# A change to a kernel

A Trainium2 kernel in raw Bass. Each change is traced through the code before it is run; then its result is given, and at the end why.

## The inputs

The reference program's inputs, by name, type and shape:

~~~text
x: float32 [32, 128, 2048]
itok_B_1_7: int32 [32]
itok_B_1_14: int32 [32]
L0_cond_weight: float32 [2048, 2048]
L0_cond_bias: float32 [2048]
L0_cond_lora_a_weights: float32 [8, 16, 2048]
L0_cond_lora_b_weights: float32 [8, 2048, 16]
L0_cond_scaling_factors: float32 [8]
L1_cond_weight: float32 [16, 2048, 2048]
~~~

## The kernel

This version passes the check below. Parts that the changes do not touch are left out, as marked.

~~~python
from contextlib import ExitStack
import concourse.bass as bass
from concourse import mybir
F32 = mybir.dt.float32
F32R = mybir.dt.float32r
I32 = mybir.dt.int32
ALU = mybir.AluOpType
P = 128
NB = 32
T = 16
HT = 8
G = 4
NG = 2
NQ = 8
NA = 8
RANK = 16
NW = 16
C1 = 4
PART = (1, 0, 3, 2)
NU = 8
K = 7
NRAW = 8
NS = 6
NOST = 4
IDS = 5 * NB + 3
STEP = 2048.0
WARM = 10
MM = 0.2267
STEP_US = 48 * MM
LEAD = 13.0
XS_AHEAD = 6.0
X_ROLE = {"b11": (0, 0), "b12": (0, 1), "b21": (1, 0), "b22": (1, 1)}
W_ROLE = {"a11": (0, 0), "a12": (0, 1), "a21": (1, 0), "a22": (1, 1)}
X_PLAIN = (("x", 0, 0), ("x", 1, 0), ("x", 0, 0), ("t", 0), ("x", 1, 1), ("x", 1, 1), ("t", 1))
X_ADDED = {2: (0, 1), 3: (1, 1), 4: (0, 1), 6: (1, 0)}
X_SAVED = {2: 0, 3: 1}
W_PLAIN = (("w", 0, 0), ("w", 0, 1), ("s", 0), ("s", 1), ("s", 2), ("s", 3), ("w", 1, 1))
UNIT = (1, 0, -1, 0, 1, 0, 1)
ORDER = [(0, 0), (0, 1), (1, 0), (1, 1)] + [(g, n) for g in range(NG) for n in range(2, K)]
GRP, NUM = zip(*ORDER)
POS = {gn: q for q, gn in enumerate(ORDER)}
SLOT = ({"X": 0, "Y": 1, "Q": 2, "Z": 1}, {"P": 1, "X": 2, "Y": 2, "Q": 0, "Z": 1})
TARGET = (("X", "Y", "Q", "X", "X", "Z", "X"), ("P", "Y", "Q", "X", "X", "Z", "X"))
STORES = {(0, "Y"): 1, (1, "P"): 2, (0, "Z"): 3, (1, "Z"): 4, (0, "X"): 1, (1, "Q"): 2, (1, "Y"): 1, (0, "Q"): 2, (1, "X"): 3}
FREE_BEHIND = {(1, "P"): (0, "Y"), (0, "Q"): (1, "Y"), (1, "Q"): (0, "X"), (0, "Z"): (1, "P"), (1, "Z"): (0, "Z")}
HOME = {"Y": (0, 0), "Z": (0, 1), "X": (1, 0), "Q": (1, 1)}
MADE_OF = ((1, 0), (1, 1), (0, 0), (0, 1))
MADE = ((1, "m1", 0), (2, "m2", 3))
MADE_AT = (10.0, 22.0, 34.0, 46.0, 58.0, 70.0, 130.0, 146.0)
ADD_FROM = (116.0, 196.0, 396.0)
ADD_EVERY = (10.0, 10.0, 8.0)
class Eight:
    t = ("b11", "b21", "b11", "b21", "b12", "b22", "b12", "b22")
    w = ("a11", "a12", "a21", "a22", "a11", "a12", "a21", "a22")
    blk = (None, 0, None, 2, None, 1, None, 3)
    new_t = (0, 1, 4, 5)
    fresh = (0, 2, 4, 6)
    turn = (0, 2, 4, 6)
    first = (1, 3, 5, 7)
    last = {0: 1, 2: 3, 1: 5, 3: 7}
    x_need = ("b11", "b21", "b12", "b22")
    x_done = (("b11", 0), ("b21", 1), ("b12", 4), ("b22", 5))
    w_need = ("a11", "a12", "a21", "a22")
    w_done = (("a11", 4), ("a12", 5), ("a21", 6), ("a22", 7))
class Seven:
    t = ("b11", "b21", "b11", "b11", "b12", "b22", "b21")
    w = ("a11", "a12", "a11", "a21", "a11", "a12", "a22")
    blk = (0, 0, 1, 3, 3, 1, 2)
    new_t = (0, 1, 2, 3, 4, 5, 6)
    fresh = (0, 1, 3)
    turn = (0, 1, 2, 3, 4, 5, 6)
    first = (0, 2, 3, 6)
    last = {0: 1, 1: 5, 3: 4, 2: 6}
    x_need = ("b11", "b12", "b22", "b21")
    x_done = (("b11", 3), ("b12", 4), ("b22", 5), ("b21", 6))
    w_need = ("a21", "a22", "a11", "a12")
    w_done = (("a21", 3), ("a11", 4), ("a12", 5), ("a22", 6))
PLAIN = (0,)
FORM = [Eight if q in PLAIN else Seven for q in range(NG * K)]
STEPS = [(q, i) for q in range(NG * K) for i in range(len(FORM[q].t))]
NSTEP = len(STEPS)
BEGIN = [STEPS.index((q, 0)) for q in range(NG * K)]
TILES = [(role, h) for role in FORM[POS[0, 2]].w_need for h in range(2)]
def last_step(q, blk):
    return BEGIN[q] + FORM[q].last[blk]
def evicts(s):
    q, i = STEPS[s]
    return FORM[q].blk[i] is not None
def place_steps():
    sets, x_slot, x_step, prior_ev, prior_x = [], [], [], [], []
    side = slot = 1
    for s, (q, i) in enumerate(STEPS):
        form = FORM[q]
        side ^= i in form.turn
        sets.append(side)
        before = [u for u in range(s) if sets[u] == side]
        prior_ev.append(before[-1] if i in form.turn and before else None)
        if i in form.new_t:
            slot ^= 1
            x_slot.append(slot)
            x_step.append(s)
            users = [u for u in range(s) if x_slot[u] == slot]
            prior_x.append(users[-1] if users else None)
        else:
            x_slot.append(x_slot[s - 2])
            x_step.append(x_step[s - 2])
            prior_x.append(None)
    if sets[-1] == 0:
        sets = [1 - k for k in sets]
    if x_slot[-1] == 0:
        x_slot = [1 - k for k in x_slot]
    return sets, x_slot, x_step, prior_ev, prior_x
SETS, X_SLOT, X_STEP, PRIOR_EV, PRIOR_X = place_steps()
def place_tiles(needs, dones):
    slots, freed = [dict(zip(needs[0], range(4)))], [{}]
    for q in range(1, NG * K):
        was = dones[q - 1]
        slots.append({role: slots[-1][old] for role, (old, _) in zip(needs[q], was)})
        freed.append({role: (old, BEGIN[q - 1] + i) for role, (old, i) in zip(needs[q], was)})
    return slots, freed
XS, X_FREED = place_tiles([f.x_need for f in FORM], [f.x_done for f in FORM])
WS, W_FREED = place_tiles([f.w_need for f in FORM], [f.w_done for f in FORM])
def plan_blocks():
    blocks = []
    for s in range(NSTEP):
        for ot in range(4):
            blocks.append(("W", s, ot))
            if (s, ot) == (NSTEP - 5, 3):
                blocks += [("LA", 0, 0), ("LA", 0, 1)]
            if s == NSTEP - 1 and ot in (0, 1):
                blocks += [("LB", 0, 4 * ot + i) for i in range(4)]
    late = {0: {(1, 1): [8, 9], (1, 2): [10], (2, 0): [11], (2, 1): [12], (3, 0): [13], (3, 1): [14], (4, 0): [15]},
            2: {(1, 2): [8], (2, 2): [9], (3, 2): [10], (4, 1): [11], (4, 2): [12], (5, 2): [13], (6, 2): [14],
                (7, 2): [15]}}
    for q in range(NQ):
        for kc in range(C1):
            for u in range(NU):
                for j in range(3):
                    blocks.append(("S", q, kc, u, j))
                    if q == kc == 0:
                        blocks += [("LB", 0, ot) for ot in late[0].get((u, j), [])]
                    if q + 1 == NQ:
                        continue
                    if kc == 0 and (u, j) in (((0, 2), (5, 2)) if q else ((2, 2), (6, 2))):
                        blocks.append(("LA", q + 1, u // 4))
                    if kc == 1 and j == 2:
                        blocks.append(("LB", q + 1, u))
                    if kc == 2:
                        blocks += [("LB", q + 1, ot) for ot in late[2].get((u, j), [])]
    return blocks
def cost_of(b):
    if b[0] == "S":
        return (12 if b[4] == 0 else 6) * MM
    return {"W": 12 * MM, "LA": 2.1, "LB": 0.24}[b[0]]
def program(nc, xt, x1, a0, w0, w1, bt, bias, ids, scal, eye, out):
    blocks = plan_blocks()
    at = {b: n for n, b in enumerate(blocks)}
    ts, te, now = [], [], 0.0
    for b in blocks:
        ts.append(now)
        now += cost_of(b)
        te.append(now)
    end1 = te[at["W", NSTEP - 1, 3]]
    def t_of(s):
        if s < 0:
            return s * STEP_US
        return ts[at["W", s, 0]] if s < NSTEP else end1 + (s - NSTEP) * STEP_US
    def ev_key(s, ot):
        return te[at["W", s, ot if s == NSTEP - 1 else 3]] + 0.4 + 0.1 * ot
    def made_key(p):
        return MADE_AT[p]
    def add_key(n, p):
        return ADD_FROM[n - 1] + ADD_EVERY[n - 1] * p
    def s_slot(b):
        return (3 * b[3] + b[4]) % NS
    def yadd_key(q, ot):
        key = te[at["LB", q, ot]] + 0.3
        if q == 0 and ot >= HT:
            key = max(key, end1 + (7.4 if ot < 12 else 17.0) + 0.2 * ot)
        return key
    def first_free(n):
        if n < 4:
            return max(s for s in range(NSTEP) if X_SLOT[s] == n // 2)
        return max(w for w in range(2 * NSTEP) if w % 3 == n - 4) // 2
    splits = []
    for s, (q, i) in enumerate(STEPS):
        for h in range(2):
            key = t_of(s) + (24 * h - 48) * MM + (3.2 if FORM[q] is Seven and (i, h) == (4, 0) else 0.25)
            splits.append((key - (6.0 if s == 0 else 0.0), "W", (s, h)))
        if X_STEP[s] == s:
            for c in range(2):
                splits.append((t_of(s - 1) + 0.2 + 1.6 * c - (6.0 if s == 0 else 0.0), "T", (s, c)))
    weights = [b for b in blocks if b[0] == "S"]
    for n, b in enumerate(weights):
        if n >= NS:
            m = n - NS
            prior = weights[m + 1] if b[4] == 1 else weights[m]
            free = te[at[prior]]
        else:
            free = te[at["W", first_free(n), 3]]
        key = end1 + 0.2 + 1.5 * (n - 2) if 2 <= n < NS else free + 0.2
        splits.append((max(key, ts[at[b]] - LEAD), "S", b[1:]))
    for q in range(NQ):
        for b in range(G):
            for half in range(2):
                if q == 0 and half == 0:
                    key = te[at["LB", 0, 7]] + 3.2 + 1.2 * b
                elif q == 0:
                    for part in range(2):
                        key = yadd_key(0, 11 + 4 * part) + 1.0 + 1.0 * b
                        splits.append((key, "Y", (0, 1, b, part)))
                    continue
                else:
                    key = te[at["S", q - 1, C1 - 1, 7 if half else 3, 2]] + (1.0 if half else 0.5) + 4.0 * b
                splits.append((key, "Y", (q, half, b, 2)))
        for half in range(2):
            for pair in range(2):
                if q == 0:
                    key = t_of(NSTEP - 2) + 3.0 + pair if half == 0 else te[at["LB", 0, 7]] + 5.0 + 3.6 * pair
                elif half == 0:
                    key = ts[at["S", q - 1, 1, 0, 0]] - 10.0 + 4.0 * pair
                else:
                    key = te[at["LB", q, 7]] + 0.5 + 2.0 * pair
                splits.append((key, "BS", (q, half, pair)))
    splits.sort(key=lambda t: (t[0], t[1], t[2]))
    number = {(kind, *index): n for n, (_, kind, index) in enumerate(splits)}
    split_key = {(kind, *index): key for key, kind, index in splits}
    def lo_key(*what):
        return split_key[what] + 1.2
    loads = []
    for q in range(NG * K):
        n = NUM[q]
        for role in X_ROLE:
            for c in range(2):
                if q == 0:
                    key = -30.0 + {"b11": 1.5, "b21": 6.0, "b12": 16.0, "b22": 18.0}[role] + 1.2 * c
                else:
                    key = lo_key("T", X_FREED[q][role][1], c) + 1.5
                loads.append((key, "x", (q, role, c)))
                if n in X_SAVED:
                    loads.append((key + 22.0, "xsave", (q, role, c)))
        for role in W_ROLE:
            for h in range(2):
                if q == 0:
                    key = -30.0 + {"a11": 1.0, "a12": 4.0, "a21": 10.0, "a22": 13.0}[role] + 1.2 * h
                else:
                    key = lo_key("W", W_FREED[q][role][1], h) + 1.5
                loads.append((key, "w", (q, role, h)))
    for p in range(8):
        for i in range(4):
            loads.append((made_key(p) - 12.0 + 0.1 * i, "made", (p, i)))
        for n in range(2):
            loads.append((made_key(p) + 3.0 + 3.0 * n, "keep", (p, n)))
            loads.append((add_key(n + 1, 0) - 44.0 + 4.0 * p, "base", (n + 1, p)))
    tile_no = [None] * NRAW
    free_at = []
    for role in ("a21", "a11", "a12", "a22"):
        for h in range(2):
            step = BEGIN[-1] + dict(FORM[-1].w_done)[role]
            free_at.append((WS[NG * K - 1][role] * 2 + h, lo_key("W", step, h) + 1.0, ("W", step, h)))
    free_at = {k: (key, what) for k, key, what in free_at}
    raw_user = {k: what for k, (_, what) in free_at.items()}
    free_at = {k: key for k, (key, _) in free_at.items()}
    raw_of, raw_prior, raw_fill, fills = {}, {}, {}, [0] * NRAW
    for key, kind, index in splits:
        if kind not in ("S", "BS"):
            continue
        what = (kind, *index)
        k = min(free_at, key=lambda i: free_at[i])
        raw_of[what], raw_prior[what] = k, raw_user[k]
        fills[k] += 32 if kind == "BS" else 16
        raw_fill[what] = fills[k]
        loads.append((free_at[k], "raw", what))
        raw_user[k], free_at[k] = what, key + 1.5
    adds, sums = [], []
    for q in range(NG * K):
        n, s0 = NUM[q], BEGIN[q]
        for role in ("a11", "a22"):
            for h in range(2):
                if UNIT[n]:
                    if q == 0:
                        key = {"a11": -28.0, "a22": 0.0}[role] + 4.0 * h
                    else:
                        key = lo_key("W", W_FREED[q][role][1], h) + 11.0
                    adds.append((key, "unit", (q, role, h)))
        if n in X_ADDED:
            for role in X_ROLE:
                for c in range(2):
                    adds.append((lo_key("T", X_FREED[q][role][1], c) + 10.5, "acc", (q, role, c)))
        if FORM[q] is Eight:
            continue
        for h in range(2):
            adds.append((t_of(s0 - 2 + h) + 0.3, "s1", (q, h)))
            adds.append((t_of(s0 + h) + 0.3, "s2", (q, h)))
            adds.append((t_of(s0 + 2) + 0.3 + 2.5 * h, "s4", (q, h)))
            adds.append((t_of(s0 + 3) + 0.3 + 2.5 * h, "s3", (q, h)))
        for c in range(2):
            sums.append((t_of(s0 - 1) + 6.0 + 0.1 * c, "t3", (q, c)))
            sums.append((t_of(s0 - 1) + 8.3 if c == 0 else t_of(s0) + 6.5, "t2", (q, c)))
            sums.append((t_of(s0) + 8.0 + 0.1 * c, "t4", (q, c)))
            sums.append((t_of(s0 + 1) + 8.0 + 0.1 * c, "t1", (q, c)))
    for g in range(NG):
        q3 = POS[g, 3]
        z_at = {0: (q3, 3), 1: (q3 + 1, 2), 3: (q3 + 1, 3), 2: (q3 + 1, 4)}
        if FORM[q3] is Eight:
            z_at = {0: (q3, 4), 2: (q3, 6), 1: (q3, 7), 3: (q3 + 1, 2)}
        w_at = {0: (q3 + 2, 2), 2: (q3 + 2, 3), 3: (q3 + 2, 4), 1: (q3 + 3, 2)}
        for blk in range(4):
            for oh in range(2):
                for name, (q, i) in (("z", z_at[blk]), ("w", w_at[blk])):
                    sums.append((t_of(BEGIN[q] + i) + 8.3 + 0.1 * oh, name, (g, blk, oh)))
    for p in range(8):
        for n in range(2):
            adds.append((made_key(p) + 3.0 * n, MADE[n][1], (p,)))
        for n in range(1, 4):
            adds.append((add_key(n, p), "more", (n, p)))
    for key, kind, index in splits:
        if kind == "S" and index[2] // 2 == PART[index[1]]:
            adds.append((key - 1.0, "eye", index))
    adds.sort(key=lambda t: (t[0], t[1], t[2]))
    pool_no, count = {}, 0
    for _, kind, index in adds:
        if kind not in ("acc", "more"):
            count += 1
            pool_no[(kind, *index)] = count
    sums.sort()
    sum_no = {(kind, *index): i + 1 for i, (_, kind, index) in enumerate(sums)}
    fast, slow = [], []
    for s, (q, i) in enumerate(STEPS):
        if evicts(s):
            for ot in range(4):
                (fast if NUM[q] in (0, 2) and i in FORM[q].first else slow).append((ev_key(s, ot), s, ot))
    fast.sort()
    slow.sort()
    ev_no = {(s, ot): i + 1 for rows in (fast, slow) for i, (_, s, ot) in enumerate(rows)}
    by_copy = {(s, ot) for _, s, ot in fast}
    def out_no(q, kc, b):
        return (q * C1 + kc) * G + b
    for g in range(NG):
        for name, n in (("Y", 1), ("Z", 5), ("X", 6), ("Q", 4)):
            for blk in range(4):
                key = ev_key(last_step(POS[g, n], blk), 3) + 1.2
                if name == "Q":
                    key = max(k for k, kind, index in sums if kind == "w" and index[:2] == (g, blk)) + 3.0
                if name == "Z":
                    key = t_of(BEGIN[POS[g, 6]]) + (3.0 + 5.0 * blk if g == 0 else 1.5 * (0, 2, 3, 1)[blk] - 7.0)
                if (g, name) == (0, "X") and blk:
                    key = t_of(BEGIN[POS[1, 2]]) + {1: 5.0, 3: 16.0, 2: 30.0}[blk]
                loads.append((key, "store", (g, name, blk)))
    for blk in range(4):
        loads.append((ev_key(last_step(POS[1, 0], blk), 3) + 6.0, "store", (1, "P", blk)))
        loads.append((t_of(BEGIN[POS[1, 3]] + (-1, 1, 5, 2)[blk]), "back", (blk,)))
    la_key = ev_key(last_step(NG * K - 2, 2), 3) + 6.0
    for q in range(NQ):
        if q == 0:
            loads += [(la_key + kh, "la", (0, kh)) for kh in range(2)]
            for b in range(G):
                loads.append((la_key - XS_AHEAD, "xs", (0, 0, b)))
                loads.append((t_of(BEGIN[-1]) - 3.0, "xs", (0, 1, b)))
                loads.append((t_of(BEGIN[-1] + 3) + 5.0, "y", (0, 0, 2, b)))
                loads.append((ev_key(NSTEP - 2, 3) + 7.0, "y", (0, 1, 0, b)))
                loads.append((ev_key(NSTEP - 1, 3) + 3.0, "y", (0, 1, 1, b)))
        else:
            begin = ts[at["S", q - 1, 0, 0, 0]]
            first = te[at["LA", q - 1, 0]] + 45.0 if q > 1 else te[at["LA", 0, 0]] + 6.0
# ... lines 366 to 383 left out
    loads.sort(key=lambda t: (t[0], t[1], t[2]))
    with ExitStack() as ctx:
        def sem(name):
            return ctx.enter_context(nc.semaphore(name))
        def sb(name, shape, dt=F32, where=ctx):
            return where.enter_context(nc.sbuf_tensor(name, shape, dt))
# ... lines 390 to 427 left out
        bank = [ctx.enter_context(nc.psum_tensor(f"acc{i}", [P, 512], F32)) for i in range(8)]
# ... lines 429 to 452 left out
        s_lo = sem("s_lo")
        s_mm = sem("s_mm")
        s_copy = sem("s_copy")
        s_ev = sem("s_ev")
# ... lines 457 to 464 left out
        w_sums = nc.dram_tensor("w_sums", (4, 2, 2, 2, P, 1024), F32).ap()
        x_sums = nc.dram_tensor("x_sums", (NG, 2, 2, 2, 2, P, 1024), F32).ap()
        x_part = nc.dram_tensor("x_part", (4, P, 2048), F32).ap()
        y0 = nc.dram_tensor("y0", (NB, 2, P, 1024), F32).ap()
# ... lines 469 to 479 left out
        def x_tile(q, role, c):
            return xb[:, XS[q][role], c, :]
        def w_tile(q, role, h):
            return wb[:, WS[q][role], h, :]
        def x_ready(eng, q, role, c):
            if (q, role) in added_no:
                eng.wait_ge(s_xa[XS[q][role]][c], added_no[q, role])
            else:
                eng.wait_ge(s_xb[XS[q][role]][c], 16 * (q + 1))
        def x_saved(eng, q, role, c):
            if (q, role) in saved_no:
                eng.wait_ge(s_xv[XS[q][role]][c], saved_no[q, role])
        def w_loaded(eng, q, role, h):
            eng.wait_ge(s_wb[WS[q][role]][h], 16 * (q + 1))
        def w_ready(eng, q, role, h):
            if ("unit", q, role, h) in pool_no:
                eng.wait_ge(s_pool, pool_no["unit", q, role, h])
            else:
                w_loaded(eng, q, role, h)
        def ev_done(eng, s, ot):
            eng.wait_ge(s_copy if (s, ot) in by_copy else s_ev, ev_no[s, ot])
        def stored(eng, g, name, blk):
            eng.wait_ge(s_y0[SLOT[g][name]][blk], 16 * STORES[g, name])
        def free_slot(eng, g, name, blk):
            if (g, name) in FREE_BEHIND:
                stored(eng, *FREE_BEHIND[g, name], blk)
        def blk_view(slot, blk):
            return acc[:, slot, blk, :].rearrange("p (b m) -> p b m", b=G)
        def tile_view(slot, blk, ot):
            return blk_view(slot, blk)[:, :, P * ot:P * ot + P]
        def made_tile(p, i):
            c = (4 * (p % 2) + i) * 1024
            return acc[:, 2].rearrange("p k n -> p (k n)")[:, c:c + 1024]
        def made_loaded(eng, p, i):
            eng.wait_ge(s_ml[p % 2][i], 16 * (p // 2 + 1))
        def made_kept(eng, p, n):
            eng.wait_ge(s_mv[p % 2][n], 16 * (p // 2 + 1))
        def sum_stored(eng, n, p):
            if n == 0:
                made_kept(eng, p, 0)
            else:
                eng.wait_ge(s_more[p], 16 * n)
        def w_part(big_o, big_k, p):
            role, h = TILES[p]
            o, k = W_ROLE[role]
            return w0[2 * big_o + o, 2 * big_k + k, h]
        def w_sum(n, p):
            role, h = TILES[p]
            o, k = W_ROLE[role]
            return w_sums[n, o, k, h]
        def bank_at(s, ot):
            return bank[4 * SETS[s] + ot]
        def by_batch(t):
            return t[:].rearrange("p (b n) -> p b n", b=G)
        def lb_bank(q, ot):
            if ot < 8:
                return ot % 4
            return 4 + (ot % 4 if q else ot % 3)
        def la_bank(q):
            return bank[7] if q else bank[3]
        def acca_of(q, b):
            return la_bank(q)[32 * b:32 * b + 32, P * b:P * b + P]
        def s_bank(kc, b):
            return bank[4 * (kc % 2) + b]
        def x_half(q, kh, b):
            return ystage[:, 1, b, :] if (q, kh) == (0, 1) else xst[:, b, :]
        def load_order(eng, what, q):
            top = (NB, NW, NA, 2)[what]
            lo, hi = (G * q, G * q + G) if what < 3 else (q, q + 1)
            _, values = nc.values_load_multi_w_load_instructions(
                order_i[0:1, what, lo:hi], engines=[eng.engine], min_val=0, max_val=top - 1)
            return values
        def load_flags(eng, what, top):
            _, values = nc.values_load_multi_w_load_instructions(
                order_i[0:1, what, 0:NQ], engines=[eng.engine], min_val=0, max_val=top)
            return values
# ... lines 556 to 574 left out
        scalar_tasks, vector_tasks = [], []
        for n, (key, kind, index) in enumerate(splits):
            scalar_tasks.append((key, "hi", n, index))
            vector_tasks.append((key + 1.2, "lo", n, index))
        for key, s, ot in fast:
            scalar_tasks.append((key, "ev", 0, (s, ot)))
        for key, s, ot in slow:
            vector_tasks.append((key, "ev", 0, (s, ot)))
        for key, kind, index in sums:
            vector_tasks.append((key, kind, 0, index))
        vector_tasks.append((4.0, "order", 0, ()))
# ... lines 586 to 594 left out
        scalar_tasks.sort(key=lambda t: (t[0], t[2], t[1], t[3]))
        vector_tasks.sort(key=lambda t: (t[0], t[2], t[1], t[3]))
# ... lines 597 to 608 left out
        def _(eng):
            registers = {}
            def order(what, q):
                if (what, q) not in registers:
                    registers.pop((what, q - 3), None)
                    registers[what, q] = load_order(eng, what, q)
                return registers[what, q]
# ... lines 616 to 632 left out
            def save_x(q, role, c):
                k, j = X_ROLE[role]
                x_ready(eng, q, role, c)
                eng.dma_start(x_sums[GRP[q], X_SAVED[NUM[q]], k, j, c], x_tile(q, role, c))\
                    .then_inc(s_xv[XS[q][role]][c], 16)
# ... lines 638 to 650 left out
            def load_made(p, i):
                if p >= 2:
                    eng.wait_ge(s_pool, pool_no[MADE[i // 2][1], p - 2])
                    if i in (1, 2):
                        made_kept(eng, p - 2, i - 1)
                eng.dma_start(made_tile(p, i), w_part(*MADE_OF[i], p)).then_inc(s_ml[p % 2][i], 16)
            def keep_made(p, n):
                tile, kind, what = MADE[n]
                eng.wait_ge(s_pool, pool_no[kind, p])
                eng.dma_start(w_sum(what, p), made_tile(p, tile)).then_inc(s_mv[p % 2][n], 16)
            def base_sum(n, p):
                eng.dma_start(w_sum(n, p), w_part(0, 0, p)).then_inc(s_base[n - 1], 16)
# ... lines 663 to 681 left out
            def part_back(blk):
                stored(eng, 0, "Q", blk)
                stored(eng, 1, "P", blk)
                eng.dma_start(acc[:, SLOT[1]["X"], blk, :], x_part[blk]).then_inc(s_back[blk], 16)
            def y0_stored(slot, blks=range(4)):
                for blk in blks:
                    eng.wait_ge(s_y0[slot][blk], 16 * (2, 4, 3)[slot])
# ... lines 689 to 705 left out
            for key, kind, index in loads:
# ... lines 707 to 709 left out
                if kind == "x":
                    if index[:2] != (0, "b11"):
                        load_x(*index)
                elif kind == "xsave":
# ... lines 714 to 720 left out
                elif kind == "base":
                    base_sum(*index)
                elif kind == "store":
                    store_y0(*index)
                elif kind == "back":
                    part_back(*index)
                elif kind == "raw":
                    load_raw(index)
                elif kind == "la":
                    q, kh = index
                    if q == 0:
                        y0_stored(1, (2,))
                    else:
                        eng.wait_ge(s_mm, at["LA", q - 1, kh] + 1)
                    for b in range(G):
                        src = a0[bass.ds(order(2, q)[b], 1), b % 2, kh].rearrange("a p n -> (a p) n")
                        eng.dma_start(la_s[:, kh, b, :], src).then_inc(s_la[kh], 16)
                elif kind == "xs":
                    q, kh, b = index
                    if (q, kh, b) == (0, 1, 0):
                        y0_stored(0, (2, 3))
                    elif (q, kh, b) == (0, 0, 0):
                        y0_stored(1, (0, 1))
                    elif kh and q:
                        eng.wait_ge(s_mm, at["LA", q, 0] + 1)
                    elif q:
                        eng.wait_ge(s_mm, at["LA", q - 1, 1] + 1)
                    src = xt[bass.ds(order(0, q)[b], 1), kh].rearrange("a p n -> (a p) n")
                    eng.dma_start(x_half(q, kh, b), src).then_inc(s_xs[kh], 16)
                elif kind == "y":
                    q, half, part, b = index
                    cols = slice(0, 1024) if part == 2 else slice(512 * part, 512 * part + 512)
                    if q:
                        for p in (0, 1) if (q, half) == (1, 1) else (2,):
                            eng.wait_ge(s_lo, number["Y", q - 1, half, b, p] + 1)
                    elif b == 0 and half == 0:
                        y0_stored(0)
                        y0_stored(1)
                        for blk in range(4):
                            stored(eng, 0, "Q", blk)
                    elif b == 0:
                        if part == 0:
                            eng.wait_ge(s_mm, at["LA", 0, 1] + 1)
                        y0_stored(2, (2 * part, 2 * part + 1))
                    done = s_ys[2 if part == 1 else half]
                    src = y0[bass.ds(order(0, q)[b], 1), half].rearrange("a p n -> (a p) n")
                    eng.dma_start(ystage[:, half, b, cols], src[:, cols]).then_inc(done, 16)
                elif kind == "out":
                    q, kc, b = index
                    i = out_no(q, kc, b)
                    batch = order(0, q)[b]
                    eng.wait_ge(s_ev1, i + 1)
                    dst = out[bass.ds(batch, 1), :, PART[kc] * 512:PART[kc] * 512 + 512]
                    eng.dma_start(dst.rearrange("a p n -> (a p) n"), ost[:, i % NOST, :]).then_inc(s_out[i % NOST], 16)
                else:
                    eng.dma_start(scal_s[:], scal).then_inc(s_const, 16)
                    eng.dma_start(bias_s[:], bias).then_inc(s_const, 16)
            for k in range(NOST):
                eng.wait_ge(s_out[k], 16 * (NB * C1 // NOST))
        @block.gpsimd
        def _(eng):
            eng.memset(tiny[:, 0:1], 0.0).then_inc(s_ones, 1)
            eng.memset(ones, 1.0).then_inc(s_ones, 1)
            eng.wait_ge(s_eye, 16)
            def beside(eng, s):
                if s in before_ev:
                    eng.wait_ge(*before_ev[s])
                eng.wait_ge(s_mm, at["W", s, 3] + 1)
            for key, kind, index in adds:
                if kind == "acc":
                    q, role, c = index
                    k, j = X_ROLE[role]
                    big_k, big_j = X_ADDED[NUM[q]]
                    eng.wait_ge(s_xb[XS[q][role]][c], 16 * (q + 1))
                    eng.dma_start(x_tile(q, role, c), x1[GRP[q], 2 * big_k + k, 2 * big_j + j, c],
                                  accum_op=ALU.add).then_inc(s_xa[XS[q][role]][c], 16)
                    continue
                if kind == "more":
                    n, p = index
                    if n == 3:
                        made_kept(eng, p, 1)
                    else:
                        eng.wait_ge(s_base[n - 1], 128)
                    if n > 1:
                        eng.wait_ge(s_more[p], 16 * (n - 1))
                    if n != 2:
                        made_kept(eng, p, 0)
                    eng.dma_start(w_sum(n, p), w_part(1, 0, p) if n == 2 else w_sum(0, p), accum_op=ALU.add,
                                  max_dma_last_dim=4096).then_inc(s_more[p], 16)
                    continue
                if kind == "unit":
                    q, role, h = index
                    w_loaded(eng, q, role, h)
                    v = w_tile(q, role, h).rearrange("p (s n) -> p s n", s=2)[:, :, 256 * h:256 * h + P]
                    ins = eng.tensor_tensor(v, v, eye_s[:], ALU.add if UNIT[NUM[q]] > 0 else ALU.subtract)
                elif kind == "s1":
                    q, h = index
                    beside(eng, BEGIN[q] - 3 + h)
                    w_loaded(eng, q, "a21", h)
                    w_ready(eng, q, "a22", h)
                    a21, a22 = w_tile(q, "a21", h), w_tile(q, "a22", h)
                    ins = eng.tensor_tensor(a21, a21, a22, ALU.add)
                elif kind == "s2":
                    q, h = index
                    beside(eng, BEGIN[q] - 1 + h)
                    eng.wait_ge(s_lo, number["W", BEGIN[q], h] + 1)
                    eng.wait_ge(s_pool, pool_no["s1", q, h])
                    s1, a11 = w_tile(q, "a21", h), w_tile(q, "a11", h)
                    ins = eng.tensor_tensor(a11, s1, a11, ALU.subtract)
                elif kind == "s4":
                    q, h = index
                    beside(eng, BEGIN[q] + 1)
                    eng.wait_ge(s_lo, number["W", BEGIN[q] + 1, h] + 1)
                    eng.wait_ge(s_pool, pool_no["s2", q, h])
                    s2, a12 = w_tile(q, "a11", h), w_tile(q, "a12", h)
                    ins = eng.tensor_tensor(a12, a12, s2, ALU.subtract)
                elif kind == "s3":
                    q, h = index
                    beside(eng, BEGIN[q] + 2)
                    eng.wait_ge(s_lo, number["W", BEGIN[q] + 2, h] + 1)
                    eng.wait_ge(s_pool, pool_no["s4", q, h])
                    s2, a22 = w_tile(q, "a11", h), w_tile(q, "a22", h)
                    ins = eng.tensor_tensor(s2, a22, s2, ALU.subtract)
                elif kind in ("m1", "m2"):
                    p, = index
                    i = 0 if kind == "m1" else 2
                    made_loaded(eng, p, i)
                    made_loaded(eng, p, i + 1)
                    ins = eng.tensor_tensor(made_tile(p, 1 if i == 0 else 2), made_tile(p, i), made_tile(p, i + 1),
                                            ALU.subtract)
                else:
                    q, kc, u, j = index
                    what = ("S", q, kc, u, j)
                    eng.wait_ge(s_raw[raw_of[what]], raw_fill[what])
                    t, c = raw[:, raw_of[what], :], 2 * u % 4
                    for s2 in range(2):
                        v = t[:, 512 * s2 + P * (c + s2):512 * s2 + P * (c + s2) + P]
                        ins = eng.tensor_tensor(v, v, eye_s[:, 0], ALU.add)
                ins.then_inc(s_pool, 1)
        @block.scalar
        def _(eng):
            for c in range(2):
                eng.dma_start(x_tile(0, "b11", c), x1[0, 0, 0, c]).then_inc(s_xb[0][c], 16)
            eng.wait_ge(s_ones, 1)
            eng.copy(tiny[:, 1:2], tiny[:, 0:1])
            for key, what, n, index in scalar_tasks:
                if what == "ev1":
                    q, kc, b = index
                    if n >= NOST:
                        eng.wait_ge(s_out[n % NOST], 16 * (n // NOST))
                    eng.wait_ge(s_mm, at["S", q, kc, NU - 1, max(0, b - 1)] + 1)
                    eng.copy(ost[:, n % NOST, :], s_bank(kc, b)[:]).then_inc(s_ev1, 1)
                    continue
                if what == "ev":
                    s, ot = index
# ... lines 876 to 879 left out
                    free_slot(eng, g, name, blk)
                    eng.wait_ge(s_mm, at["W", s, ot] + 1)
                    eng.copy(tile_view(slot, blk, ot), by_batch(bank_at(s, ot))).then_inc(s_copy, 1)
                    continue
                kind = splits[n][1]
                if kind == "W":
                    s, h = index
# ... lines 887 to 889 left out
                    else:
                        eng.wait_ge(s_pool, pool_no[("s2", "s1", "s3", "s4")[i - 2], q, h])
                    tile = 2 * s + h - 3
                    if tile >= 0:
                        eng.wait_ge(s_mm, at["W", tile // 2, 2 * (tile % 2) + 1] + 1)
                elif kind == "T":
                    s, c = index
# ... lines 897 to 899 left out
                    else:
                        eng.wait_ge(s_sum, sum_no[{2: "t2", 3: "t1", 4: "t3", 6: "t4"}[i], q, c])
                    if PRIOR_X[s] is not None:
                        eng.wait_ge(s_mm, at["W", PRIOR_X[s], 3] + 1)
                elif kind == "Y":
                    q, half, b, part = index
                    last_ot = HT * half + (3 if part == 0 else 7)
                    eng.wait_ge(s_ya, T * q + last_ot + 1)
                    if q:
                        eng.wait_ge(s_mm, at["S", q - 1, C1 - 1, 7 if half else 3, 2] + 1)
                    elif half:
                        for blk in range(4):
# ... lines 912 to 914 left out
                elif kind == "BS":
                    q, half, two = index
                    if half:
                        eng.wait_ge(s_mm, at["LB", q, 7] + 1)
                    elif q:
                        eng.wait_ge(s_mm, at["LB", q - 1, 15] + 1)
                    else:
                        for blk in range(4):
# ... lines 923 to 927 left out
                    ins.then_inc(s_hi, 1)
                    continue
                else:
                    q, kc, u, j = index
# ... lines 932 to 937 left out
                    if m >= 0:
                        eng.wait_ge(s_mm, at[weights[m + 1] if j == 1 else weights[m]] + 1)
                    else:
                        eng.wait_ge(s_mm, at["W", first_free(m + NS), 3] + 1)
                src, hi, _ = split_views(kind, index)
                eng.copy(hi, src).then_inc(s_hi, 1)
        @block.vector
        def _(eng):
# ... lines 946 to 969 left out
            for key, what, n, index in vector_tasks:
                if what == "order":
# ... lines 972 to 979 left out
                    eng.tensor_tensor(order_i[:, 3, 0:NQ], quads[:, :, 2], quads[:, :, 3], ALU.not_equal)\
                        .then_inc(s_order, 1)
                    continue
                if what == "mask":
                    eng.wait_ge(s_const, 32)
# ... lines 985 to 992 left out
                    eng.wait_ge(s_mask, 3)
                    continue
                if what in ("t1", "t2", "t3", "t4"):
                    q, c = index
                    b11, b12, b21, b22 = (x_tile(q, role, c) for role in X_ROLE)
                    if what == "t3":
                        x_saved(eng, q, "b12", c)
                        x_ready(eng, q, "b12", c)
                        x_ready(eng, q, "b22", c)
                        ins = eng.tensor_tensor(b12, b22, b12, ALU.subtract)
                    elif what == "t2":
                        eng.wait_ge(s_lo, number["T", BEGIN[q], c] + 1)
                        eng.wait_ge(s_sum, sum_no["t3", q, c])
                        x_saved(eng, q, "b11", c)
                        ins = eng.tensor_tensor(b11, b11, b12, ALU.add)
                    elif what == "t4":
                        eng.wait_ge(s_lo, number["T", BEGIN[q] + 1, c] + 1)
                        eng.wait_ge(s_sum, sum_no["t2", q, c])
                        x_saved(eng, q, "b21", c)
                        ins = eng.tensor_tensor(b21, b21, b11, ALU.subtract)
                    else:
                        eng.wait_ge(s_lo, number["T", BEGIN[q] + 2, c] + 1)
                        eng.wait_ge(s_sum, sum_no["t4", q, c])
                        ins = eng.tensor_tensor(b11, b22, b11, ALU.subtract)
                    ins.then_inc(s_sum, 1)
                    continue
                if what in ("z", "w"):
                    g, blk, oh = index
# ... lines 1021 to 1029 left out
                    else:
                        eng.wait_ge(s_sum, sum_no["z", g, blk, oh])
                        eng.tensor_tensor(q, x, q, ALU.add).then_inc(s_sum, 1)
                    continue
                if what == "low":
                    q, = index
                    eng.wait_ge(s_mm, at["LA", q, 1] + 1)
                    if q:
                        eng.wait_ge(s_mm, at["LB", q - 1, T - 1] + 1)
                    for b in range(G):
                        rows, cols = slice(32 * b, 32 * b + 32), slice(P * b, P * b + P)
# ... lines 1041 to 1050 left out
                    ins.then_inc(s_low, 1)
                    continue
                if what == "yadd":
                    q, ot = index
                    eng.wait_ge(s_mm, at["LB", q, ot] + 1)
                    half = ot // HT
                    if q == 0 and ot >= 12:
# ... lines 1058 to 1061 left out
                    eng.scalar_tensor_tensor(out=v, in0=by_batch(bank[lb_bank(q, ot)]), scalar=bias_s[:, ot:ot + 1],
                                             in1=v, op0=ALU.add, op1=ALU.add).then_inc(s_ya, 1)
                    continue
                if what == "ev":
                    s, ot = index
# ... lines 1067 to 1089 left out
                    else:
                        ev_done(eng, BEGIN[q] + {1: 0, 4: 3, 5: 2}[i], ot)
                    eng.wait_ge(s_mm, at["W", s, ot] + 1)
                    got = by_batch(bank_at(s, ot))
                    if k == 5 and opens:
# ... lines 1095 to 1100 left out
                    ins.then_inc(s_ev, 1)
                    continue
                kind = splits[n][1]
                eng.wait_ge(s_hi, n + 1)
                if kind == "BS":
                    _, two = index[1:]
                    src = raw[0:2 * RANK, raw_of[(kind,) + index], :]
                    eng.tensor_tensor(bs[64:96, two, :], src, bs[0:32, two, :], ALU.subtract).then_inc(s_lo, 1)
                    continue
                src, hi, lo = split_views(kind, index)
                eng.tensor_tensor(lo, src, hi, ALU.subtract).then_inc(s_lo, 1)
        @block.tensor
        def _(eng):
# ... lines 1114 to 1123 left out
            for blk in blocks:
                if blk[0] == "W":
# ... lines 1126 to 1156 left out
                    for i, (kt, v, w) in enumerate(order_of):
# ... lines 1158 to 1166 left out
                        ins = eng.matmul(dst, ws1[:, k, v, col:col + P],
                                         tx[:, X_SLOT[s], w, 512 * kt:512 * kt + 512],
                                         start=fresh and i == 0, stop=i == 11, skip_group_check=True)
                    ins.then_inc(s_mm, 1)
                elif blk[0] == "LA":
                    _, q, kh = blk
# ... lines 1173 to 1181 left out
                    for t in range(HT):
                        for b in range(G):
                            ins = eng.matmul(acca_of(q, b), la_s[:, kh, b, 32 * t:32 * t + 32],
                                             x_half(q, kh, b)[:, P * t:P * t + P],
                                             start=(kh == 0 and t == 0), stop=(kh == 1 and t == HT - 1),
                                             tile_position=(0, 32 * b), skip_group_check=True)
                    ins.then_inc(s_mm, 1)
                elif blk[0] == "LB":
                    _, q, ot = blk
# ... lines 1191 to 1203 left out
                    for two in range(2):
                        cols = slice(2 * P * two, 2 * P * two + 2 * P)
                        ins = eng.matmul(dst[:, cols], bs[0:96, two, P * (ot % HT):P * (ot % HT) + P],
                                         lows[0:96, cols], start=True, stop=True, skip_group_check=True)
                    ins.then_inc(s_mm, 1)
                else:
                    _, q, kc, u, j = blk
# ... lines 1211 to 1241 left out
                    for i, (v, w) in enumerate(((0, 0), (0, 1), (1, 0)) if w_lo_first or not y_parts else
# ... lines 1243 to 1245 left out
                        if v:
                            for m in y_parts:
                                eng.wait_ge(s_lo, m)
                        for s2 in range(2):
                            unit = (2 * u + s2 + HT) % T
                            part = ws2[:, n, w, 512 * s2:512 * s2 + 512]
                            if j == 2:
                                part = ws2[:, bass.ds(slot, 1), w, 512 * s2:512 * s2 + 512]\
                                    .rearrange("p a n -> p (a n)")
                            for b in lanes:
                                ins = eng.matmul(s_bank(kc, b)[:], ops[:, unit, v, P * b:P * b + P], part,
                                                 start=u == 0 and s2 == 0 and i == 0,
                                                 stop=u == NU - 1 and s2 == 1 and i == 2)
                    ins.then_inc(s_mm, 1)
def kernel(x, itok_B_1_7, itok_B_1_14, L0_cond_weight, L0_cond_bias, L0_cond_lora_a_weights,
           L0_cond_lora_b_weights, L0_cond_scaling_factors, L1_cond_weight):
# ... lines 1262 to 1266 left out
    at = np.arange(NB)
# ... lines 1268 to 1276 left out
    arrays = {
# ... lines 1278 to 1285 left out
        "ids": c(np.hstack([np.tile(id14, (NB, 1)), id14[:, None], np.tile(at, (NB, 1)), at[:, None],
                            np.asarray(itok_B_1_7)[:, None], at[:, None] < at, STEP * (at[:, None] > at),
                            np.tile(places, (NB, 1))]).astype(np.int32)),
        "scal": c(np.broadcast_to(np.concatenate([np.asarray(L0_cond_scaling_factors), np.arange(NA)])
                                  .astype(np.float32), (P, 2 * NA))),
        "eye": np.tile(np.eye(P, dtype=np.float32), (1, 2)),
    }
    nc = bacc.Bacc("TRN2", target_bir_lowering=False, num_devices=1, dynamic_dma_scratch_size=1024)
    aps = {name: nc.dram_tensor(name, a.shape, mybir.dt.from_np(a.dtype), kind="ExternalInput").ap()
           for name, a in arrays.items()}
    o = nc.dram_tensor("out", (NB, P, T * P), F32, kind="ExternalOutput").ap()
# ... lines 1297 to 1300 left out
~~~

## The check

Each version is built for the chip and then run in the instruction-level simulator with its race detector on. The run must end, and the outputs must be finite and agree with the reference within bounds. A version can fail by a data race, a semaphore race, a deadlock, NaN or inf, wrong values, a read of memory that it has not written, or a refusal by the build. The simulator fills memory that was never written with NaN and refuses most reads of bytes that still belong to an earlier tile.

## Change 1, to the kernel above

~~~diff
--- before.py
+++ after.py
@@ -46,9 +46,9 @@
 HOME = {"Y": (0, 0), "Z": (0, 1), "X": (1, 0), "Q": (1, 1)}
 MADE_OF = ((1, 0), (1, 1), (0, 0), (0, 1))
 MADE = ((1, "m1", 0), (2, "m2", 3))
-MADE_AT = (10.0, 22.0, 34.0, 46.0, 58.0, 70.0, 130.0, 146.0)
-ADD_FROM = (116.0, 196.0, 396.0)
-ADD_EVERY = (10.0, 10.0, 8.0)
+MADE_AT = (40.0, 50.0, 60.0, 70.0, 112.0, 124.0, 136.0, 148.0)
+ADD_FROM = (130.0, 194.0, 386.0)
+ADD_EVERY = (8.0, 8.0, 8.0)
 class Eight:
     t = ("b11", "b21", "b11", "b21", "b12", "b22", "b12", "b22")
     w = ("a11", "a12", "a21", "a22", "a11", "a12", "a21", "a22")
@@ -75,7 +75,7 @@
     x_done = (("b11", 3), ("b12", 4), ("b22", 5), ("b21", 6))
     w_need = ("a21", "a22", "a11", "a12")
     w_done = (("a21", 3), ("a11", 4), ("a12", 5), ("a22", 6))
-PLAIN = (0,)
+PLAIN = ()
 FORM = [Eight if q in PLAIN else Seven for q in range(NG * K)]
 STEPS = [(q, i) for q in range(NG * K) for i in range(len(FORM[q].t))]
 NSTEP = len(STEPS)
@@ -182,14 +182,16 @@
         if n < 4:
             return max(s for s in range(NSTEP) if X_SLOT[s] == n // 2)
         return max(w for w in range(2 * NSTEP) if w % 3 == n - 4) // 2
+    def begins(s):
+        return {0: -6.0, 2: 4.5}.get(s, 0.0)
     splits = []
     for s, (q, i) in enumerate(STEPS):
         for h in range(2):
             key = t_of(s) + (24 * h - 48) * MM + (3.2 if FORM[q] is Seven and (i, h) == (4, 0) else 0.25)
-            splits.append((key - (6.0 if s == 0 else 0.0), "W", (s, h)))
+            splits.append((key + begins(s), "W", (s, h)))
         if X_STEP[s] == s:
             for c in range(2):
-                splits.append((t_of(s - 1) + 0.2 + 1.6 * c - (6.0 if s == 0 else 0.0), "T", (s, c)))
+                splits.append((t_of(s - 1) + 0.2 + 1.6 * c + begins(s), "T", (s, c)))
     weights = [b for b in blocks if b[0] == "S"]
     for n, b in enumerate(weights):
         if n >= NS:
@@ -233,7 +235,7 @@
         for role in X_ROLE:
             for c in range(2):
                 if q == 0:
-                    key = -30.0 + {"b11": 1.5, "b21": 6.0, "b12": 16.0, "b22": 18.0}[role] + 1.2 * c
+                    key = -30.0 + {"b11": 1.5, "b21": 6.0, "b12": 14.0, "b22": 12.0}[role] + 1.2 * c
                 else:
                     key = lo_key("T", X_FREED[q][role][1], c) + 1.5
                 loads.append((key, "x", (q, role, c)))
@@ -242,7 +244,7 @@
         for role in W_ROLE:
             for h in range(2):
                 if q == 0:
-                    key = -30.0 + {"a11": 1.0, "a12": 4.0, "a21": 10.0, "a22": 13.0}[role] + 1.2 * h
+                    key = -30.0 + {"a11": 1.0, "a12": 4.0, "a21": 10.0, "a22": 11.0}[role] + 1.2 * h
                 else:
                     key = lo_key("W", W_FREED[q][role][1], h) + 1.5
                 loads.append((key, "w", (q, role, h)))
@@ -279,7 +281,7 @@
             for h in range(2):
                 if UNIT[n]:
                     if q == 0:
-                        key = {"a11": -28.0, "a22": 0.0}[role] + 4.0 * h
+                        key = {"a11": -28.0, "a22": 10.0}[role] + 4.0 * h
                     else:
                         key = lo_key("W", W_FREED[q][role][1], h) + 11.0
                     adds.append((key, "unit", (q, role, h)))
@@ -290,11 +292,21 @@
         if FORM[q] is Eight:
             continue
         for h in range(2):
-            adds.append((t_of(s0 - 2 + h) + 0.3, "s1", (q, h)))
-            adds.append((t_of(s0 + h) + 0.3, "s2", (q, h)))
+            if q == 0:
+                adds.append((11.0 + 4.0 * h, "s1", (q, h)))
+                adds.append((16.0 + 3.0 * h, "s2", (q, h)))
+            else:
+                adds.append((t_of(s0 - 2 + h) + 0.3, "s1", (q, h)))
+                adds.append((t_of(s0 + h) + 0.3, "s2", (q, h)))
             adds.append((t_of(s0 + 2) + 0.3 + 2.5 * h, "s4", (q, h)))
             adds.append((t_of(s0 + 3) + 0.3 + 2.5 * h, "s3", (q, h)))
         for c in range(2):
+            if q == 0:
+                sums.append((t_of(1) + 0.5 + 1.5 * c, "t3", (q, c)))
+                sums.append((t_of(1) + 1.0 + 1.5 * c, "t2", (q, c)))
+                sums.append((t_of(1) + 8.0 + 0.1 * c, "t4", (q, c)))
+                sums.append((t_of(1) + 9.0 + 0.1 * c, "t1", (q, c)))
+                continue
             sums.append((t_of(s0 - 1) + 6.0 + 0.1 * c, "t3", (q, c)))
             sums.append((t_of(s0 - 1) + 8.3 if c == 0 else t_of(s0) + 6.5, "t2", (q, c)))
             sums.append((t_of(s0) + 8.0 + 0.1 * c, "t4", (q, c)))
@@ -785,7 +797,8 @@
             def beside(eng, s):
                 if s in before_ev:
                     eng.wait_ge(*before_ev[s])
-                eng.wait_ge(s_mm, at["W", s, 3] + 1)
+                if s >= 0:
+                    eng.wait_ge(s_mm, at["W", s, 3] + 1)
             for key, kind, index in adds:
                 if kind == "acc":
                     q, role, c = index
~~~

### Trace

1. Hunks in order.
- `MADE_AT`, `ADD_FROM`, `ADD_EVERY`: sort keys of the made tiles (`acc[:, 2]`) and of the DRAM sums `w_sums`.
- `PLAIN = ()`: `FORM[0]` becomes `Seven`, which alters `STEPS`, `BEGIN`, `SETS`, `X_SLOT`, `XS`, `WS` and the eviction lists.
- `begins(s)`: step 2 splits move by +4.5.
- Load keys of b12, b22 and a22 for q=0.
- The unit a22 key becomes 10 and 14.
- s1, s2 and t1 to t4 get special keys for q=0.
- `beside` skips the matmul wait for s<0.

2. Step tables. `NSTEP` goes from 99 to 98 and `BEGIN` is 0, 7, 14, ..., 91. Every Seven step turns and takes a new t, so with the last value forced to 1, `SETS[s] = X_SLOT[s] = s % 2`. The end keeps its parity: `SETS[97]=1` and `SETS[93]=1`, with LA still placed after step NSTEP-5. Does the bank plan break? `PRIOR_EV` is None for steps 0 and 1, and 0 for step 2. Seven marks 0 and 1 fresh, so both bank sets open with `start`. Part of the PE block is left out, but Seven already runs from odd and even steps (BEGIN 8 and 15 before).

3. Tile slots. Seven's `x_need` gives b11=0, b12=1, b22=2, b21=3. The scalar prologue increments `s_xb[0][c]`, which fits b11 in slot 0. From q=1 on, `XS` is the same as before, because the old Eight-to-Seven map gave the same slots. `WS[0]` is a21=0, a22=1, a11=2, a12=3; q=1 gets a21=0, a22=2 (after a11, step 4), a11=3 (after a12, step 5), a12=1 (after a22, step 6). The final W map is one turn further round a 3-cycle than before. `raw_user` and `free_at` are computed from `WS[NG * K - 1]`, so they follow. `load_raw` is left out.

4. `first_free` with 196 W tiles: n=4 gives w=195, step 97; n=5 gives w=193, step 96. These are the last uses of ws1 slots 0 and 1, and the scalar wait on `at["W", first_free(m + NS), 3]` covers the h=1 half.

5. First W splits on ScalarE. Keys: T(0,0) -16.7, W(0,0) -16.6, T(0,1) -15.1, W(0,1) -11.2; T(1) 0.2 and 1.8; W(1) 0.25 and 5.7; eviction of step 0 at 11.3 to 11.6; T(2,0) 15.58, W(2,0) 15.63, T(2,1) 17.18, W(2,1) 21.07; T(3,0) 21.96, W(3,0) 22.01. The delay of step 2 does not carry it past step 3. Both hi and lo tasks use the same sorted `splits`, so `number` agrees with the counts of `s_hi` and `s_lo`.

6. GpSimd in q=0: unit a11 at -28 and -24; unit a22(0) 10; s1(0) 11; unit a22(1) 14; s1(1) 15; s2(0) 16; s2(1) 19; s4 at 22.1 and 24.6; s3 at 32.9 and 35.4. Can s1 precede its operands? It waits `w_loaded(a21)` and `w_ready(a22)`; the latter waits `pool_no["unit", ...]`, placed earlier for each h. `beside(-3 + h)` would formerly have looked up `at["W", -3, 3]`, a missing key; `if s >= 0` removes that. s2(0) calls `beside(-1)`, also skipped, but still waits `number["W", 0, 0] + 1`, so plain a11 has been split before it is overwritten. s2(1) waits matmul step 0, which needs the step 0 splits.

7. Overwrites of a12 and a11 by s4 and s3 wait for lo of W(1,h) and W(2,h). W(2,h) waits s2(h), which is earlier on GpSimd than s4. No cycle appears here. `before_ev` is left out, so its wait cannot be traced.

8. VectorE sums. Keys: t3(0) 11.38, t2(0) 11.88, t3(1) 12.88, t2(1) 13.38; lo T(2,0) 16.78, lo W(2,0) 16.83, lo T(2,1) 18.38; t4 18.88 and 18.98; t1 19.88 and 19.98. Is anything asked of VectorE before it can happen? t3 waits the loads of b12 and b22, both issued at negative keys. t2 waits lo of T(0,c). Scalar T(2,c) waits t2(c), and lo T(2,c) follows. t4 waits lo T(1,c), at 1.4 and 3.0, then t2. t1 waits lo T(2,c) and t4. Thus b11 holds t2 until T(2,c) has read it, and t4 has read it before t1 overwrites it. T(3) waits t1. The extra +4.5 has not been given to t1, but t1 at 19.88 still lies behind lo T(2,1) at 18.38. Consecutive VectorE dependencies carry `s_sum` waits; the Trainium skill (VectorE: DVE Perf Modes) says the drain alone does not make them safe.

9. Step 1 now evicts on VectorE at 22.17 to 22.47, around lo W(2,1) at 22.27. Could VectorE block that split for ever? The eviction needs matmul step 1 alone, whose T(1) and W(1) low parts finished by 6.9. It waits `ev_done` of step 0, which ScalarE copies at 11.3 before T(2). Steps 0, 2, 3 and 6 are fast copies for n=0; 1, 4 and 5 are adds through `{1: 0, 4: 3, 5: 2}`, the right partners for blocks 0, 3 and 1. Part of that branch is left out, though q=2 already uses n=0 with Seven.

10. Made tiles. p=0 loads at 28 and m1/m2 run at 40 and 43, keeps at 43 and 46; p=2 loads at 48 after both. p=3 loads at 58 behind keeps of p=1 at 53 and 56. p=4 loads at 100 behind p=2's keeps at 63 and 66; p=7 loads at 136 behind p=5's at 127 and 130, and is kept at 151 and 154. The load's `s_pool` and `made_kept` waits order the reuse of `acc[:, 2]`. The next owner there, (1,"Y"), evicts at q=3, step 21, near 240; its wait may be in the left-out part.

11. GpSimd against the sync queue. At 54.7 s1(1,0) needs a21 and a22 of q=1, loaded at about 24.7 and 38.5 on sync; only the made loads of p=0 and p=1 lie between, and these have no waits. Unit a22(2,0) at 124.2 needs a load keyed 114.7, before keep(4,0) at 115. Each blocked sync keep waits for an earlier GpSimd key, so no cycle forms.

12. DRAM sums. Base n=1 is issued at 86 to 114, while the first `more` is at 130 and waits `s_base[0] >= 128` and `made_kept(p, 0)`. n=2 runs 194 to 250 after base at 150 to 178; n=3 runs 386 to 442 behind `made_kept(p, 1)` and `s_more >= 32`. The Trainium skill (DMA: Bandwidth & Descriptors) says an accumulate must wait for the earlier DMA's semaphore on those bytes; these waits do that. The consumers' loads are keyed near 253, 330, 410 and 485, behind those keys; `load_w` is left out.

13. Reload of q=0 slots by q=1: T frees at steps 3, 4, 5, 6 and W frees at 3, 4, 5, 6. The sums that also read b22, b12 and a22 come earlier in the split chain. The waits in `load_x` and `load_w` are left out, but the freed steps are computed from `FORM`.

14. Forecast. No cycle, unwritten read or overlapping access follows from the printed lines. The riskiest new access is t1 overwriting b11 while T(2,c), delayed by 4.5, still needs it; `eng.wait_ge(s_lo, number["T", BEGIN[q] + 2, c] + 1)` closes it, and t1's key stays behind that split in VectorE's order. The residual risk is a hidden wait such as `before_ev`. A pass is expected.

Verdict before the run: it passes the check (chance of passing: 80 in 100).

### Result

The version passed the check.

## Why change 1 passed

A near version deadlocked:

~~~text
DeadlockException: Deadlock detected!
simulate(): machine quiescent with 6 timeline(s) still parked — deadlock:
  Core 0: SP waits for an instruction of its own.
  Core 0: SP is stuck at I-109 (DMACopy, kernel.py:668): s_mv0_1 (Sem150) is 0 and must be >= 16. SP I-115 (DMACopy, kernel.py:672) would add 16, but comes 3 instructions after this wait, on the same engine; 3 more instructions would add to it.
  Core 0: DVE is stuck at I-15955 (TensorTensor, kernel.py:1124): s_hi (Sem181) is 31 and must be >= 32. ACT I-11513 (TensorCopy, kernel.py:956) would add 1, but comes 1 instruction after I-11512, where ACT is stuck; 1228 more instructions would add to it.
[cut]
~~~

From that version to this one:

~~~diff
--- before.py
+++ after.py
@@ -47,7 +47,7 @@
 MADE_OF = ((1, 0), (1, 1), (0, 0), (0, 1))
 MADE = ((1, "m1", 0), (2, "m2", 3))
-MADE_AT = (46.0, 54.0, 62.0, 70.0, 118.0, 128.0, 138.0, 190.0)
-ADD_FROM = (130.0, 208.0, 386.0)
-ADD_EVERY = (9.5, 7.0, 8.0)
+MADE_AT = (40.0, 50.0, 60.0, 70.0, 112.0, 124.0, 136.0, 148.0)
+ADD_FROM = (130.0, 194.0, 386.0)
+ADD_EVERY = (8.0, 8.0, 8.0)
 class Eight:
     t = ("b11", "b21", "b11", "b21", "b12", "b22", "b12", "b22")
~~~

The place that could most easily break is the reuse of `acc[:, 2]` by the made tiles. `load_made(p, 2)` calls `made_kept(eng, p - 2, 1)`, and the DMA that meets this wait is issued by `keep_made(p - 2, 1)` on the same SP queue. The code shows the rule: `loads` is sorted by key and SP runs it in order, so the keep must sort before the load. The load key is `MADE_AT[p]` - 11.8 and the keep key is `MADE_AT[p - 2]` + 6, so entries two apart need more than 17.8 between them.

The new `MADE_AT` has gaps of 20, 20, 52, 54, 24 and 24. The tightest start is keep (0, 1) at 46 before load (2, 2) at 48.2.

The near version had 46 and 62, a gap of 16: the load sorted at 50.2 and the keep at 52. Its message says this: SP I-109 waits for `s_mv0_1` to reach 16 while SP I-115, 3 instructions later on the same engine, would add it. These are likely `load_made(2, 2)` and `keep_made(0, 1)`, since `s_mv[0][1]` is the even-p keep of n=1. The DVE and ACT stalls likely follow from loads stuck behind I-109.

On a chip. No chip run of this version is shown, and a pass in the simulator leaves that open.

The trace in hindsight. Step 10 decided it: it set the p=2 loads at 48 against keeps at 43 and 46. It omitted p=5 (112 after 73 and 76) and p=6 (124 after 115 and 118), which also hold. Step 14 ranked `t1` as riskiest; that is closed, but the near run broke at step 10's place.

Step 11, "only the made loads of p=0 and p=1 lie between", is false: q=1 loads such as a21 h=1 at 30.2 and b12 c=0 at 35.5 also lie there. Step 12, "410, and 485", should be about 405.6 and 481.7 for the first loads; the order still holds.

Steps 2, 3, 7, 9, 10, 12 and 13 leaned on left-out lines. The pass settles the `before_ev`, `load_x` and `load_w` doubts for the simulator only.

To carry over. When sort keys place a DMA that waits and the DMA that satisfies the wait on one in-order issuing queue, compute both keys for every reuse of the buffer and check that the producer sorts first.
